# Schedule of the unit-0 maximum chunks in the opening phase, and PSUM bank use around the on-chip transfer of unit 0's maxima

A Trainium2 kernel in raw Bass, reviewed for correctness before it was run.

## The reference

~~~python
import numpy as np
import jax
import jax.numpy as jnp
def _softmax(x, axis=-1):
    return jax.nn.softmax(x, axis=axis)
def _gelu(x):
    return jax.nn.gelu(x, approximate=True)
def _silu(x):
    return jax.nn.silu(x)
def _sigmoid(x):
    return jax.nn.sigmoid(x)
def _layernorm(x, axis=-1, eps=1e-05):
    m = jnp.mean(x, axis=axis, keepdims=True)
    v = jnp.var(x, axis=axis, keepdims=True)
    return (x - m) / jnp.sqrt(v + eps)
def _scatter_add(tgt, idx, src, axis=0):
    return tgt.at[idx].add(src)
def _segment_sum(src, seg, n):
    return jax.ops.segment_sum(src, seg, n)
kernel_name = 'mk_seq_postln_d1_jaxref_r8_7c0e26'
def setup_inputs(seed: int=0):
    np.random.seed(seed)
    _w = jnp.asarray
    def _L0_attn_setup():
        import jax, jax.numpy as jnp
        import numpy as np
        B, T, D = (1, 256, 512)
        H, G = (32, 8)
        HD = D // H
        REP = H // G
        KV_DIM = 2 * HD * G
        key = jax.random.key(seed)
        k0, k1, k2, k3 = jax.random.split(key, 4)
        x = jax.random.normal(k0, (B, T, D), dtype=jnp.float32)
        Wq = jax.random.normal(k1, (D, D), dtype=jnp.float32) * 0.02
        Wkv = jax.random.normal(k2, (D, KV_DIM), dtype=jnp.float32) * 0.02
        Wo = jax.random.normal(k3, (D, D), dtype=jnp.float32) * 0.02
        bo = jnp.zeros((D,), dtype=jnp.float32)
        return {'x': x, 'Wq': Wq, 'Wkv': Wkv, 'Wo': Wo, 'bo': bo}
    _L0_attn_in = _L0_attn_setup()
    def _L0_ffn_setup():
        import jax, jax.numpy as jnp
        import numpy as np
        B_, S, D_IN, D_OUT = (4, 256, 512, 512)
        N, RANK, ALPHA = (8, 16, 32)
        SCALE = ALPHA / RANK
        key = jax.random.key(seed)
        kx, ka, kb, kw, kbias = jax.random.split(key, 5)
        x = jax.random.normal(kx, (B_, S, D_IN), dtype=jnp.float32)
        lora_A = jax.random.normal(ka, (N, RANK, D_IN), dtype=jnp.float32) * (1.0 / np.sqrt(D_IN))
        lora_B = jax.random.normal(kb, (N, D_OUT, RANK), dtype=jnp.float32) * (1.0 / np.sqrt(RANK))
        W = jax.random.normal(kw, (D_OUT, D_IN), dtype=jnp.float32) * (1.0 / np.sqrt(D_IN))
        bias = jax.random.normal(kbias, (D_OUT,), dtype=jnp.float32) * 0.01
        lora_weights = jnp.full((N,), 1.0 / N, dtype=jnp.float32)
        return {'x': x, 'lora_A': lora_A, 'lora_B': lora_B, 'W': W, 'bias': bias, 'lora_weights': lora_weights}
    _L0_ffn_in = _L0_ffn_setup()
    _d = {'L0_attn_x': _L0_attn_in['x'], 'L0_attn_Wq': _L0_attn_in['Wq'], 'L0_attn_Wkv': _L0_attn_in['Wkv'], 'L0_attn_Wo': _L0_attn_in['Wo'], 'L0_attn_bo': _L0_attn_in['bo'], 'L0_ffn_lora_A': _L0_ffn_in['lora_A'], 'L0_ffn_lora_B': _L0_ffn_in['lora_B'], 'L0_ffn_W': _L0_ffn_in['W'], 'L0_ffn_bias': _L0_ffn_in['bias'], 'L0_ffn_lora_weights': _L0_ffn_in['lora_weights']}
    _x0 = _d['L0_attn_x']
    _d['L0_attn_x'] = jax.random.normal(jax.random.fold_in(jax.random.key(seed), 1), (1, 1024, 512), dtype=_x0.dtype)
    del _x0
    return _d
def reference(L0_attn_x, L0_attn_Wq, L0_attn_Wkv, L0_attn_Wo, L0_attn_bo, L0_ffn_lora_A, L0_ffn_lora_B, L0_ffn_W, L0_ffn_bias, L0_ffn_lora_weights):
    def _L0_attn_ref(x, Wq, Wkv, Wo, bo):
        import jax, jax.numpy as jnp
        import numpy as np
        B, T, D = (1, 256, 512)
        H, G = (32, 8)
        HD = D // H
        REP = H // G
        KV_DIM = 2 * HD * G
        b, t, d = x.shape
        q = jnp.dot(x, Wq).reshape(b, t, H, HD).transpose(0, 2, 1, 3)
        kv = jnp.dot(x, Wkv).reshape(b, t, G, 2, HD).transpose(2, 3, 0, 1, 4)
        k, v = (kv[:, 0], kv[:, 1])
        k = jnp.broadcast_to(k[:, :, None], (G, b, REP, t, HD)).reshape(b, H, t, HD)
        v = jnp.broadcast_to(v[:, :, None], (G, b, REP, t, HD)).reshape(b, H, t, HD)
        scores = jnp.einsum('bhqd,bhkd->bhqk', q, k)
        causal = jnp.triu(jnp.ones((t, t), dtype=bool), 1)
        scores = jnp.where(causal[None, None], -jnp.inf, scores)
        weights = jax.nn.softmax(scores * (1.0 / HD ** 0.5), axis=-1)
        ctx = jnp.einsum('bhqk,bhkd->bhqd', weights, v)
        ctx = ctx.transpose(0, 2, 1, 3).reshape(b, t, d)
        return jnp.dot(ctx, Wo) + bo
    def _L0_ffn_ref(x, lora_A, lora_B, W, bias, lora_weights):
        import jax, jax.numpy as jnp
        import numpy as np
        B_, S, D_IN, D_OUT = (4, 256, 512, 512)
        N, RANK, ALPHA = (8, 16, 32)
        SCALE = ALPHA / RANK
        h = jnp.einsum('bsd,nrd->nbsr', x, lora_A)
        coef = (SCALE * lora_weights)[:, None, None]
        lora_out = jnp.einsum('nbsr,nor->bso', h, lora_B * coef)
        base = jnp.einsum('bsd,od->bso', x, W) + bias
        return base + lora_out
    x = L0_attn_x
    x = _layernorm(x + _L0_attn_ref(x, L0_attn_Wq, L0_attn_Wkv, L0_attn_Wo, L0_attn_bo), axis=-1)
    x = _layernorm(x + _L0_ffn_ref(x, L0_ffn_lora_A, L0_ffn_lora_B, L0_ffn_W, L0_ffn_bias, L0_ffn_lora_weights), axis=-1)
    return x
_drawn_inputs = setup_inputs
def setup_inputs(seed=0):
    import zlib
    import numpy as np
    out = dict(_drawn_inputs(seed))
    spreads = {'L0_attn_bo': (0.0, 0.1), 'L0_ffn_lora_weights': (0.125, 0.2)}
    factors = {'L0_attn_Wq': 8.0, 'L0_attn_Wkv': 3.362, 'L0_attn_Wo': 3.759, 'L0_ffn_bias': 8.0}
    for name, (base, spread) in spreads.items():
        noise = np.random.default_rng([zlib.crc32(name.encode()), seed]).standard_normal(out[name].shape)
        drawn = base * np.exp(spread * noise) if base else spread * noise
        out[name] = jnp.asarray(drawn.astype(out[name].dtype))
    for name, factor in factors.items():
        out[name] = (out[name] * factor).astype(out[name].dtype)
    return out
~~~

## The kernel before

This version failed with a data race:

~~~text
PsumBankConflict: PSUM bank conflict (core 0): PE WRITE(PS) and the earlier DVE READ(PS) both use PSUM bank 1, partitions 96-127, and nothing orders them: the earlier instruction is DVE instruction #67 and engine PE is only synchronized with DVE instructions through #64. Two engines may not access one 2048-byte PSUM bank within the same 32-partition quadrant at the same time, reads included and whether or not their bytes overlap (here partitions 0-127 on DVE and 96-98 on PE): the bank is one single-ported RAM per partition and the hardware does not arbitrate. On trn2 the NEFF runs to completion and NRT reports TRAINIUM_NC_ERROR_TYPE_PSUM_COLLISION (NRT_EXEC_COMPLETED_WITH_ERR, code 1004), a colliding read can return corrupted data and a colliding Activation or DVE write is mostly dropped; measured for every pairing of a PE write, an Activation read or write and a DVE read or write in one block, clean across quadrants and across banks. Order the two with a semaphore wait, or put them on different banks. (neuron-cc's scheduler fences such pairs, in a pass concourse does not run; Tile serializes the accesses to each PSUM bank.)
[cut]
~~~

Parts that the change does not touch are left out, as marked.

~~~python
import numpy as np
import concourse.bass as bass
from concourse import mybir
from contextlib import ExitStack
F32 = mybir.dt.float32
F32R = mybir.dt.float32r
BF16 = mybir.dt.bfloat16
ACT = mybir.ActivationFunctionType
ALU = mybir.AluOpType
AX = mybir.AxisListType.X
P = 128
LOWEST = -3.0e38
EPS = 1e-5
ONE_ONE = float(np.array([0x3F803F80], np.uint32).view(np.float32)[0])
ALPHA = 32
def postln_kernel(nc, x, wq, wkv, wo, bo, lora_a, lora_b, w, bias, lora_w, xt, out):
    _, T, D = x.shape
    N_LORA, RANK, _ = lora_a.shape
    HD = 16
    H = D // HD
    G = wkv.shape[2] // HD
    REP = H // G
    NC = D // P
    NT = T // P
    HT = T // 2
    TB = HT // P
    KD = G * HD
    HC = P // HD
    SCALE = 1.0 / HD ** 0.5
    LORA_SCALE = ALPHA / RANK
    assert KD == P and N_LORA * RANK == P and D == HT == 512 and REP == 4 and NC == TB == 4
    NPART = 3
    ROWS = 6 * HD
    NROW = ROWS + NPART
    NU = 2 * G
    CYCLES = [(u, s, p) for u in range(NU) for s in range(2) for p in range(2 * (u // G) + s + 1)]
    FIRST = [CYCLES.index((u, 0, 0)) for u in range(NU)]
    NCYC = len(CYCLES)
    LEAD = 3
    SLOTS = 5
    NP_BUF = 3
    def half_of(u):
        return u // G
    HQ = HT // 2
    def key_blocks(cyc):
        p = CYCLES[cyc][2]
        return 2 * p, 2 * p + 1
    def on_diagonal(cyc):
        u, s, p = CYCLES[cyc]
        return p == 2 * half_of(u) + s
    def pieces(cyc):
        first = [(0, range(0, 2), 0), (0, range(2, 4), 0)]
        return first + ([(1, range(0, 4), P)] if on_diagonal(cyc) else [(1, heads, 0) for _, heads, _ in first])
    def last_of(u, s):
        return CYCLES.index((u, s, 2 * half_of(u) + s))
    LAST_OF = {last_of(u, s): (u, s) for u in range(NU) for s in range(2)}
    def heads_per_bank(width):
        return min(REP, HT // width) if width <= HT // 2 else 1
    def heads_in_banks(width):
        n = heads_per_bank(width)
        return [range(j, j + n) for j in range(0, REP, n)]
    CHUNKS = []
    for u in range(NU):
        for qb in range(TB):
            if half_of(u):
                CHUNKS += [(u, qb, 0, range(j, j + 1)) for j in range(REP)]
            CHUNKS += [(u, qb, 1, heads) for heads in heads_in_banks((qb + 1) * P)]
    UNIT_CHUNKS = [sum(1 for ch in CHUNKS if ch[0] < u) for u in range(NU + 1)]
    def chunk_cost(ch):
        _, qb, own, heads = ch
        if not own:
            return 65 + HT
        return len(heads) * (80 + (qb + 1) * P)
    COST = [0]
    for ch in CHUNKS:
        COST.append(COST[-1] + chunk_cost(ch))
    def rows_cycle(u):
        return (FIRST[u] - (LEAD if u > 1 else 2)) if u else -1
    ROWS_AT = {rows_cycle(u): u for u in range(1, NU)}
    SCORE_BANKS = [0]
    for c in range(NCYC):
        SCORE_BANKS.append(SCORE_BANKS[-1] + len(pieces(c)))
    PLAN_A = [(("K", 0, 0), 0), (("Q", 0, 0), 0), (("V", 0, 0), 0), (("Q", 0, 1), 4), (("VT", 0, 0), 5),
              (("Q", 0, 2), 12), (("K", 1, 0), 16)]
    JOBS = [job for job, _ in PLAN_A]
    NJOB_A = len(JOBS)
    LATER = [("Q", 0, 3), ("V", 1, 0), ("Q", 1, 0), ("VT", 1, 0), ("Q", 1, 1), ("WE", 0, 0), ("Q", 1, 2),
             ("WE", 0, 1), ("Q", 1, 3), ("WE", 0, 2), ("WE", 0, 3)]
    JOBS += LATER
    JOB = {job: n for n, job in enumerate(JOBS)}
    RING = 4
    BLOCK_CYCLES = 2 * (2 + 1 + 4)
    BY_ACT = ("V", "VT")
    PROJ = [j for j in JOBS if j[0] in ("K", "Q")]
    PROJ_A = sum(1 for j in JOBS[:NJOB_A] if j in PROJ)
    def chunks_of_job(n, part):
        before, due = PLAN_A[n - 1][1] if n else 0, PLAN_A[n][1]
        a, b = (before + (max(before, due) - before) * p // 3 for p in (part, part + 1))
        return range(a, b)
    def nth(job, kinds):
        return sum(1 for j in JOBS[:JOB[job] + 1] if j[0] in kinds)
    DVE_KINDS = ("K", "Q", "WE")
    HIGH_KINDS = ("K", "Q")
    STEPS = [(kind, b, 0) for b in range(TB) for kind in ("T1a", "T1b", "T2", "WO", "T3", "FF")]
    FILL = dict(zip((2, 4, 5, 7, 8, 10, 11, 13, 14, 16, 17), LATER))
    for n, job in enumerate(STEPS):
        b, k = divmod(n, 6)
        at = ((0, 2, 5, 7, 10, 13) if b < TB - 1 else (0, 1, 3, 6, 9, 11))[k]
        FILL[FIRST[G] + BLOCK_CYCLES * b + at] = job
    assert len(FILL) == len(LATER + STEPS) and max(FILL) < NCYC - 2 and not set(FILL) & set(ROWS_AT)
    assert list(FILL) == sorted(FILL)
    POOL_AT = {c + 1: [("low", PROJ.index(job))] for c, job in FILL.items() if job in PROJ}
    for b in range(TB):
        POOL_AT.setdefault((19, 22, 24, 25)[b], []).append(("x", b))
        POOL_AT.setdefault((16, 19, 22, 24)[b], []).append(("wo", b))
        POOL_AT.setdefault((29, 29, 31, 32)[b], []).append(("x", TB + b))
        c = [c for c, job in FILL.items() if job == ("WO", b, 0)][0] + 2
        while on_diagonal(c):
            c += 1
        POOL_AT.setdefault(c, []).append(("bias", b))
    WO_AT, LORA_AT, W_AT, SCALE_AT, X_AT = (1, 2), 3, (5, 7), 8, (8, 10, 13, 16)
    for c, job in FILL.items():
        if job[0] == "WE":
            POOL_AT.setdefault(c + 3, []).append(("we", job[2]))
    WO_HIGH_AT = [15, 18, 21, 23]
    PE_FILL = {"T1a": 520, "T1b": 520, "T2": 520, "T3": 520, "WE": 480, "VT": 300}
    DVE_FILL = {"T1a": 700, "T1b": 700, "T2": 600, "T3": 600, "WE": 700, "Q": 950, "V": 0, "VT": 0, "WO": 1850, "FF": 1850}
# ... lines 128 to 145 left out
    TURN = FIRST[G] - LEAD
    DUE = [PLAN_A[-1][1]]
    DUE += level(range(DUE[0], UNIT_CHUNKS[G + 1]), range(TURN))
    for u in range(G + 1, NU):
        DUE += level(range(UNIT_CHUNKS[u], UNIT_CHUNKS[u + 1]), range(FIRST[u - 1] - LEAD, FIRST[u] - LEAD))
    DUE += [len(CHUNKS)] * (NCYC + 1 - len(DUE))
    for u in range(1, NU):
        for c in range(rows_cycle(u) + (u == 1), NCYC):
            DUE[c] = max(DUE[c], UNIT_CHUNKS[u + 1])
    def chunks_of_cycle(c):
        lot = range(DUE[c], DUE[c + 1])
        return [lot[len(lot) * q // 4:len(lot) * (q + 1) // 4] for q in range(4)]
    MAX_BANKS, ST_BANKS = 3, 3
    PV_BANK, MISC = 6, 7
    def place_banks():
        chunk_bank, chunk_behind, misc_bank, misc_behind = [], [], {}, {}
        user = {bank: None for bank in (*range(MAX_BANKS), MISC)}
        oldest = list(user)
        held, until = None, -1
# ... lines 165 to 169 left out
        def take_misc(job, cyc):
            late = cyc < 0 or cyc >= FIRST[NU - 1] - 8
            assert not late or held in (None, MISC)
            misc_bank[job] = held if held is not None else MISC if late else oldest[0]
            misc_behind[job] = take(misc_bank[job], job)
            return misc_bank[job], cyc + 1
# ... lines 176 to 192 left out
    LONG = ("Q", "V", "WO", "FF")
    DIRECT_BANKS = (0, 1, MISC, 2)
    CHUNK_BANK, CHUNK_BEHIND, MISC_BANK, MISC_BEHIND = place_banks()
    B0 = TB
    TAIL = [("T1", 0), ("T1", 1), ("T2", 0), ("T2", 1), ("T1", 2), ("WO", 0), ("T1", 3), ("T2", 2), ("WO", 1),
            ("T2", 3), ("WO", 2), ("T3", 0), ("WO", 3), ("T3", 1), ("FF", 0), ("T3", 2), ("FF", 1), ("T3", 3),
            ("FF", 2), ("FF", 3)]
    TAIL_ACT = [("T2", 0), ("T2", 1), ("T2", 2), ("N1", 0), ("T2", 3), ("N1", 1), ("T3", 0), ("N1", 2), ("T3", 1),
                ("N1", 3), ("T3", 2), ("N2", 0), ("T3", 3), ("N2", 1), ("N2", 2)]
    TAIL_POOL = [("root", 0), ("bias", 0), ("root", 1), ("bias", 1), ("root", 2), ("root", 3), ("root", 0),
                 ("bias", 2), ("root", 1), ("bias", 3), ("root", 2), ("root", 3)]
    ALL_BANKS = MAX_BANKS + ST_BANKS
    WIDE = SCORE_BANKS[rows_cycle(NU - 1) + 1]
    LATE = [(e - WIDE) % ALL_BANKS for e in range(SCORE_BANKS[NCYC - 1], SCORE_BANKS[NCYC])]
    FREE = [bank for bank in range(ALL_BANKS) if bank not in LATE] + [MISC]
    assert len(LATE) == 3 and len(FREE) == 4
    def tail_bank(kind, i, k=0):
        if kind == "T1":
            return FREE[2 * (i % 2) + k]
        return {"T2": LATE[i % 2], "T3": LATE[i % 2], "WO": (PV_BANK, LATE[2])[i % 2], "FF": FREE[i]}[kind]
    ctx = ExitStack()
    with ctx:
        def sb(name, shape, dt=F32):
            return ctx.enter_context(nc.sbuf_tensor(name, shape, dt))
        def sem(name):
            return ctx.enter_context(nc.semaphore(name))
        X = sb("X", [P, NT, D])
        RAW = sb("RAW", [P, NU, HT])
# ... lines 221 to 223 left out
        XT = sb("XT", [P, 2, NC, T], F32R)
        WE = XT[:, 0, :, 0:D]
        WEL = XT[:, 1, :, 0:D]
        CT = XT[:, :, :, D:D + 2 * P].rearrange("p a c (b t) -> p b a c t", b=2)
        X1T = XT[:, :, :, D + 2 * P:D + 4 * P].rearrange("p a c (b t) -> p b a c t", b=2)
        WQ = sb("WQ", [P, 2, NC, D + 2 * KD], F32R)
        QS = sb("QS", [P, SLOTS, REP, HT], BF16)
        KS = sb("KS", [P, G, T], BF16)
        VX = sb("VX", [P, NT, G, 2 * HD])
        PB = sb("PB", [P, NP_BUF, REP, HT])
# ... lines 234 to 238 left out
        Z = sb("Z", [P, HT], BF16)
        scrap = sb("scrap", [P, 2, HT], BF16)
        coef = sb("coef", [P, 1])
        SEL = PB[:, NP_BUF - 1, :, :].rearrange("p j t -> p (j t)")[:, 0:(REP + 1) * NPART * ROWS // 2]
        SELS = SEL.bitcast(BF16).rearrange("p (j a r) -> p j a r", j=REP + 1, a=NPART)
        SEL_Q, SEL_K = SELS[:, 0:REP, :, :], SELS[:, REP, :, :]
        XR = X[:, :, :].rearrange("p b d -> p (b d)").rearrange("p (c t) -> p c t", c=NC)
        MX = sb("MX", [P, 2, TB, REP, 2])
        NM = sb("NM", [P, 2, TB, REP])
        NM2 = sb("NM2", [P, 2, TB, REP])
        NMP = sb("NMP", [P, 2, TB, NPART, REP], BF16)
        NMR = sb("NMR", [P, 2, HT], BF16)
# ... lines 251 to 256 left out
        TC = sb("TC", [P, 9, D])
        CTX = [TC[:, 0, :], TC[:, 1, :]]
        X1 = [TC[:, 2, :], TC[:, 3, :]]
        X1B = [TC[:, 4, :], TC[:, 5, :]]
        OUT = [TC[:, 6, :], TC[:, 7, :]]
# ... lines 262 to 270 left out
        NORM = {job: n for n, job in enumerate(norm_order)}
        PS = ctx.enter_context(nc.psum_tensor("PS", [P, 8, 512], F32))
        scr_q = nc.dram_tensor("scr_q", (2, NC, NPART, P, HT), BF16).ap()
        scr_k = nc.dram_tensor("scr_k", (2, NPART, KD, HT), BF16).ap()
# ... lines 275 to 303 left out
        max_scores = sem("max_scores")
        max_read = sem("max_read")
        nm_ready = sem("nm_ready")
        nm_parts = sem("nm_parts")
# ... lines 308 to 326 left out
        def job_bank(n):
            return PS[:, 3 + n % RING if n < NJOB_A else MISC_BANK[JOBS[n]], :]
        def freed(job):
            kind, b, _ = job
            if kind == "rows":
# ... lines 332 to 339 left out
        MISC_ORDER = [("rows", 0, 0)] + [FILL[c] if c in FILL else ("rows", ROWS_AT[c], 0)
                                         for c in range(NCYC) if c in FILL or c in ROWS_AT]
        FREED_BY_JOB = set(MISC_ORDER)
# ... lines 343 to 565 left out
        def _(act):
            def act_job(n):
                kind, h, c = JOBS[n]
                if kind == "WE":
                    act.wait_ge(*freed(JOBS[n]))
                    nc.scalar.activation(WE[:, c, :], w_raw[:, c, :], ACT.Copy).then_inc(we_high, 1)
                    return
                act.wait_ge(job_done, n + 1)
                if kind == "V":
                    nc.scalar.activation(vT, job_bank(n), ACT.Copy).then_inc(v_read, 1)
                elif kind == "VT":
                    nc.scalar.activation(VX[:, h * TB:(h + 1) * TB, :, 0:HD],
                                         job_bank(n).rearrange("p (b g d) -> p b g d", b=TB, d=HD), ACT.Copy)\
# ... lines 579 to 586 left out
            def middle_part(n):
                act.wait_ge(*freed(PROJ[n]))
                nc.scalar.activation(parts[:, n % 2, 1, :], rest[:, n % 2, :], ACT.Copy).then_inc(rest_split, 1)
            def turn_rows(u):
                act.wait_ge(nm_turned, rows_turned(u))
                if u >= 3:
                    act.wait_ge(nm_in, 16 * NPART * (u - 2))
                nc.scalar.activation(NMR[0:NPART * REP, u % 2, :], PS[0:NPART * REP, MISC_BANK["rows", u, 0], :],
                                     ACT.Copy)\
                    .then_inc(nm_rows, 1)
            def direct_keys():
                act.wait_ge(moved, 1)
                nc.scalar.activation(KS[0:ROWS, 0, 0:HT], PS[0:ROWS, MISC, :], ACT.Copy).then_inc(moved_act, 1)
            def direct_queries(j):
                act.wait_ge(moved, 2 + j)
                nc.scalar.activation(QS[0:ROWS, 0, j, :], PS[0:ROWS, DIRECT_BANKS[j], :], ACT.Copy).then_inc(moved_act, 1)
            def direct_rows(j, ready):
                act.wait_ge(nm_turned, j + 1)
                nc.scalar.activation(QS[ROWS:NROW, 0, j, :], PS[ROWS:NROW, DIRECT_BANKS[j], :], ACT.Copy)\
                    .then_inc(ready, 1)
            def evacuate(u, s):
# ... lines 608 to 612 left out
                cols = slice(s * HQ, (s + 1) * HQ)
                nc.scalar.activation(RAW[:, u, cols], PS[:, PV_BANK, cols], ACT.Copy).then_inc(raw_out, 1)
            def context_high(b, bank):
                act.wait_ge(t2_done, b + 1)
                if b >= 2:
                    act.wait_ge(wo_done, b - 1)
                nc.scalar.activation(CT[:, b % 2, 0, :, :], blocks(PS[:, bank, :]), ACT.Copy).then_inc(ct_hi, 1)
            def x1_high(b, bank):
                act.wait_ge(t3_done, b + 1)
                if b >= 2:
                    act.wait_ge(ffn_done, b - 1)
                nc.scalar.activation(X1T[:, b % 2, 0, :, :], blocks(PS[:, bank, :]), ACT.Copy).then_inc(x1_hi, 1)
            def scaled(result, n, ready):
                s = slice(n % 4, n % 4 + 1)
# ... lines 627 to 666 left out
            for c in range(NC):
                x_high_half(1, c)
                if c == 1:
                    act_job(JOB["Q", 0, 1])
                    middle_part(2)
            act_job(JOB["VT", 0, 0])
            act_job(JOB["Q", 0, 2])
            middle_part(3)
# ... lines 675 to 678 left out
            for cyc in range(NCYC):
# ... lines 680 to 683 left out
                for k in range(len(pieces(cyc))):
                    e = SCORE_BANKS[cyc] + k
                    act.wait_ge(scores, e + 1)
                    nc.scalar.activation(PB[:, cyc % NP_BUF, k, :], PS[:, score_bank(e), :], ACT.Exp, scale=SCALE)\
                        .then_inc(probs, 1)
                    kind, b, _ = FILL.get(cyc - 2, ("", 0, 0))
# ... lines 690 to 719 left out
        def _(dve):
# ... lines 721 to 725 left out
            def chunk_max(n):
                u, qb, own, heads = CHUNKS[n]
                j0, j1 = heads[0], heads[-1] + 1
                part = MX[:, u % 2, qb, :, :]
                bank = PS[:, CHUNK_BANK[n], :]
                dve.wait_ge(max_scores, n + 1)
                if not own:
                    nc.vector.tensor_reduce(part[:, j0:j1, 0:1], bank, AX, ALU.max).then_inc(max_read, 1)
                    return
                width = (qb + 1) * P
                bank = bank[:, 0:len(heads) * width].rearrange("p (j t) -> p j t", t=width)
                if n >= 2:
                    dve.wait_ge(max_read, n - 1)
                for j in heads:
                    last = nc.vector.tensor_tensor_reduce(
                        out=scrap[:, n % 2, (j - j0) * width:(j - j0 + 1) * width], in0=bank[:, j - j0, :],
                        in1=mask[:, HT - width:HT], scale=1.0, scalar=LOWEST, op0=ALU.add, op1=ALU.max,
                        accum_out=part[:, j, 1:2])
                last.then_inc(max_read, 1)
                if n + 1 == UNIT_CHUNKS[u + 1]:
                    finish_maxima(u)
            def finish_maxima(u):
                par = u % 2
                dve.wait_ge(max_read, UNIT_CHUNKS[u + 1])
                if u >= 2:
                    dve.wait_ge(nm_parts, u - 1)
                nc.vector.tensor_reduce(NM[:, par, :, :], MX[:, par, :, :, :], AX, ALU.max, negate=True)\
                    .then_inc(nm_ready, 1)
                if u:
# ... lines 755 to 762 left out
            def dve_job(n):
# ... lines 764 to 772 left out
                if kind in ("K", "Q"):
# ... lines 774 to 777 left out
                    if m < 2:
                        dve.wait_ge(rest_split, m + 1)
                        dve.wait_ge(*freed(JOBS[n]))
                        nc.vector.tensor_tensor(parts[:, s, 2, :], rest[:, s, :], parts[:, s, 1, :], ALU.subtract)\
                            .then_inc(parts_ready, 1)
                else:
                    nc.vector.tensor_tensor(w_raw[:, c, :], bank, w_raw[:, c, :], ALU.add).then_inc(job_freed, 1)
            def normalise_context(b, k, bank):
                n = 2 * b + k
                dve.wait_ge(t1_done, n + 1)
                heads = PS[:, bank, :].rearrange("p (h e) -> p h e", e=2 * HD)
                if k == 0 and b >= 2:
                    dve.wait_ge(t2_done, b - 1)
# ... lines 791 to 794 left out
            def context_low(b, bank):
                dve.wait_ge(ct_hi, b + 1)
                nc.vector.tensor_tensor(CT[:, b % 2, 1, :, :], blocks(PS[:, bank, :]),
                                        CT[:, b % 2, 0, :, :].bitcast(F32), ALU.subtract).then_inc(ct_ready, 1)
            def x1_low(b, bank):
                dve.wait_ge(x1_hi, b + 1)
                nc.vector.tensor_tensor(X1T[:, b % 2, 1, :, :], blocks(PS[:, bank, :]),
                                        X1T[:, b % 2, 0, :, :].bitcast(F32), ALU.subtract).then_inc(x1t_ready, 1)
            residuals = [0, 0]
# ... lines 804 to 808 left out
            def moments(n):
                s = n % 4
                for read, count in zip((y1_read, y2_read), residuals):
                    if count:
                        dve.wait_ge(read, count)
                link(nc.vector.bn_stats(stats[:, s, :], Y(n)))
                if n < 2 * NT - 1:
# ... lines 816 to 824 left out
            def first_residual(b, bank):
# ... lines 826 to 828 left out
                dve.wait_ge(xr_ready, b + 1)
                nc.vector.tensor_tensor(Y(n), PS[:, bank, :], X[:, b, :], ALU.add).then_inc(y1_read, 1)
                residuals[0] += 1
            def second_residual(b, bank):
# ... lines 833 to 835 left out
                dve.wait_ge(x1b_ready, b + 1)
                nc.vector.tensor_tensor(Y(n), PS[:, bank, :], X1B[b % 2], ALU.add).then_inc(y2_read, 1)
                residuals[1] += 1
            def x_low_half(h, c):
# ... lines 840 to 853 left out
            for n in range(NJOB_A):
# ... lines 855 to 859 left out
                if JOBS[n] == ("V", 0, 0):
                    for j in (1, 3):
                        dve.wait_ge(moved, 2 + j)
                        nc.vector.tensor_copy(QS[0:ROWS, 0, j, :], PS[0:ROWS, DIRECT_BANKS[j], :]).then_inc(moved_dve, 1)
            for j in (1, 3):
                dve.wait_ge(nm_turned, j + 1)
                nc.vector.tensor_copy(QS[ROWS:NROW, 0, j, :], PS[ROWS:NROW, DIRECT_BANKS[j], :]).then_inc(odd_rows, 1)
            for cyc in range(NCYC):
                kind, b, _ = job = FILL.get(cyc - 1, ("", 0, 0))
# ... lines 869 to 889 left out
            for kind, i in TAIL:
# ... lines 891 to 894 left out
                else:
                    {"T2": context_low, "WO": first_residual, "T3": x1_low, "FF": second_residual}[kind](
                        b, tail_bank(kind, i))
                    if kind in ("WO", "FF"):
                        moments(NORM[kind, b])
        @block.tensor
        def _(pe):
            def was_read(user):
                if user in FREED_BY_JOB:
                    pe.wait_ge(*freed(user))
                elif user is not None:
                    pe.wait_ge(max_read, user + 1)
            def chunk_scores(n):
                u, qb, own, heads = CHUNKS[n]
                h, g = divmod(u, G)
                if n == UNIT_CHUNKS[u]:
                    if u == 0:
                        pe.wait_ge(moved_act, 1 + REP // 2)
                        pe.wait_ge(moved_dve, REP // 2)
                    else:
                        pe.wait_ge(qs_in[u % SLOTS], 48 * (u // SLOTS + (u % SLOTS > 0)))
                    if u == 1:
                        pe.wait_ge(ks_in[0], 96)
                    if u == G:
                        pe.wait_ge(ks_in[1], 96)
                width = (qb + 1) * P if own else HT
                k0 = h * HT if own else 0
                was_read(CHUNK_BEHIND[n])
                for k, j in enumerate(heads):
                    last = nc.tensor.matmul(PS[:, CHUNK_BANK[n], k * width:(k + 1) * width],
                                            QS[0:ROWS, u % SLOTS, j, qb * P:(qb + 1) * P],
                                            KS[0:ROWS, g, k0:k0 + width], start=True, stop=True)
                last.then_inc(max_scores, 1)
            def turn_maxima(u):
                was_read(MISC_BEHIND["rows", u, 0])
                pe.wait_ge(nm_parts, u + 1)
                for qb in range(TB):
                    last = nc.tensor.matmul(PS[0:NPART * REP, MISC_BANK["rows", u, 0], qb * P:(qb + 1) * P],
                                            NMP[:, u % 2, qb, :, :].rearrange("p a j -> p (a j)"),
                                            ident_bf[:, :], start=True, stop=True)
                last.then_inc(nm_turned, 1)
            def direct(lhs, slot, bank):
                for a in range(NPART):
                    last = nc.tensor.matmul(PS[0:ROWS, bank, :], lhs[:, a, :], parts[:, slot, a, :],
                                            start=(a == 0), stop=(a == NPART - 1))
                last.then_inc(moved, 1)
            def direct_keys():
                pe.wait_ge(parts_ready, 1)
                pe.wait_ge(sel_ready, 12)
                direct(SEL_K, 0, MISC)
            def direct_queries():
                pe.wait_ge(parts_ready, 2)
                for j in range(REP):
                    if DIRECT_BANKS[j] == MISC:
                        pe.wait_ge(moved_act, 1)
                    direct(SEL_Q[:, j, :, :], 1, DIRECT_BANKS[j])
            def direct_rows():
                pe.wait_ge(nm_parts, 1)
                for j in range(REP):
                    for qb in range(TB):
                        last = nc.tensor.matmul(PS[ROWS:NROW, DIRECT_BANKS[j], qb * P:(qb + 1) * P],
                                                NMP[:, 0, qb, :, j], ident_bf[:, :], start=True, stop=True)
                    last.then_inc(nm_turned, 1)
            def share(part, parts, count):
                return range(count * part // parts, count * (part + 1) // parts)
            def halves(bank, lhs, rhs, part, parts, ready=None):
                terms = [(c, a, b) for c in range(NC) for a, b in ((0, 0), (0, 1), (1, 0))]
                for k in share(part, parts, len(terms)):
                    c, a, b = terms[k]
                    if ready is not None and (a, b) == (0, 0):
                        pe.wait_ge(*ready(c))
                    last = nc.tensor.matmul(bank, lhs(a, c), rhs(b, c), start=(k == 0), stop=(k == len(terms) - 1))
                return last
            def pe_job(n, part, parts=3):
                kind, h, c = JOBS[n]
                bank = job_bank(n)
                half = slice(h * HT, (h + 1) * HT)
                if part == 0:
                    if n >= NJOB_A:
                        was_read(MISC_BEHIND[JOBS[n]])
                    elif n >= RING:
                        pe.wait_ge(*freed(JOBS[n - RING]))
                if kind in ("K", "V", "Q"):
                    if part == 0:
                        pe.wait_ge(*{"K": (wk_split, 1), "V": (wv_split, 1), "Q": (wq_split, c + 1)}[kind])
                        if kind != "K":
                            for cc in range(NC):
                                pe.wait_ge(*x_split(h, cc))
                    col = {"K": D, "V": D + KD, "Q": c * P}[kind]
                    last = halves(bank, lambda a, cc: WQ[:, a, cc, col:col + P],
                                  lambda a, cc: XT[:, a, cc, half], part, parts,
                                  (lambda cc: x_split(h, cc)) if kind == "K" else None)
                elif kind == "VT":
                    if part == 0:
                        pe.wait_ge(*freed(("V", h, 0)))
                    for b in share(part, parts, TB):
                        last = nc.tensor.transpose(bank[:, b * P:(b + 1) * P], vT[:, b * P:(b + 1) * P], ident[:, :])
                elif kind == "WE":
                    if part == parts - 1:
                        pe.wait_ge(b_scaled, 1)
                        last = nc.tensor.matmul(bank, a_raw[:, c * P:(c + 1) * P], bT, start=True, stop=True)
                if part == parts - 1:
                    last.then_inc(job_done, 1)
            def pe_step(kind, b, bank, part, parts=3):
                h, qb = divmod(b, TB)
                bank = PS[:, bank, :]
                if kind in ("T1a", "T1b"):
                    g0 = 4 * int(kind == "T1b")
                    if part == 0:
                        pe.wait_ge(raw_out, 2 * (h * G + g0 + 3) + qb // 2 + 1)
                    for g in share(part, parts, 4):
                        last = nc.tensor.transpose(bank[:, g * P:(g + 1) * P],
                                                   RAW[:, h * G + g0 + g, qb * P:(qb + 1) * P], ident[:, :])
                    done = t1_done
                elif kind in ("T2", "T3"):
                    if part == 0:
                        pe.wait_ge(*((ctx_ready, 2 * b + 2) if kind == "T2" else (x1_ready, b + 1)))
                    src = (CTX if kind == "T2" else X1)[b % 2]
                    for c in share(part, parts, NC):
                        last = nc.tensor.transpose(bank[:, c * P:(c + 1) * P], src[:, c * P:(c + 1) * P],
                                                   ident[:, :])
                    done = t2_done if kind == "T2" else t3_done
                elif kind == "WO":
                    if part == 0:
                        pe.wait_ge(ct_ready, b + 1)
                        pe.wait_ge(wo_split, NC)
                    last = halves(bank, lambda a, c: CT[:, b % 2, a, c, :], lambda a, c: WQ[:, a, c, 0:D],
                                  part, parts)
                    done = wo_done
                else:
                    if part == 0:
                        pe.wait_ge(x1t_ready, b + 1)
                        pe.wait_ge(we_split, NC)
                    last = halves(bank, lambda a, c: X1T[:, b % 2, a, c, :],
                                  lambda a, c: (WEL if a else WE)[:, c, :], part, parts)
                    done = ffn_done
                if part == parts - 1:
                    last.then_inc(done, 1)
            def run_idle(count):
                for _ in range(count):
                    nc.tensor.matmul(PS[:, MISC, :], Z[:, 0:P], Z[:, :], start=True, stop=True)
            pe.wait_ge(zeros, 1)
            run_idle(9)
            pe.wait_ge(consts, 1)
            for n in range(NJOB_A):
                for part in range(3):
                    pe_job(n, part)
                    for k in chunks_of_job(n, part):
                        chunk_scores(k)
                if JOBS[n] == ("Q", 0, 0):
                    direct_keys()
                if JOBS[n] == ("V", 0, 0):
                    direct_queries()
            direct_rows()
            pe.wait_ge(consts, 6)
            FIRST_BEHIND = {3 + n % RING: JOBS[n] for n in range(NJOB_A - RING, NJOB_A)}
            def filler(cyc, head):
                if cyc not in FILL:
                    return
                kind, b, _ = job = FILL[cyc]
                long = kind in LONG
                if not long and head % 2 == 0:
                    return
                part, parts = (head, REP) if long else (head // 2, 2)
                if job in JOB:
                    pe_job(JOB[job], part, parts)
                else:
                    if part == 0:
                        was_read(MISC_BEHIND[job])
                    pe_step(kind, b, MISC_BANK[job], part, parts)
            def accumulate(cyc):
                u, s, p = CYCLES[cyc]
                if on_diagonal(cyc):
                    pe.wait_ge(masked, 3 * sum(1 for c in LAST_OF if c <= cyc))
                pe.wait_ge(probs, SCORE_BANKS[cyc + 1])
                if cyc == 0:
                    pe.wait_ge(*freed(FIRST_BEHIND[PV_BANK]))
                if p == 0 and u + s:
                    pe.wait_ge(raw_out, 2 * u + s)
                for k, (i, heads, skip) in enumerate(pieces(cyc)):
                    width = HQ - skip
                    for n, j in enumerate(heads):
                        last = nc.tensor.matmul(PS[32 * j:32 * j + 32, PV_BANK, s * HQ + skip:(s + 1) * HQ],
                                                VX[:, key_blocks(cyc)[i], u % G, :],
                                                PB[:, cyc % NP_BUF, k, n * width:(n + 1) * width],
                                                start=(p == 0 and i == 0), stop=(on_diagonal(cyc) and i == 1))
                last.then_inc(pv_done, 1)
            def piece_scores(cyc, k):
                u, s, _ = CYCLES[cyc]
                i, heads, skip = pieces(cyc)[k]
                kb = key_blocks(cyc)[i]
                e = SCORE_BANKS[cyc] + k
                if e < ST_BANKS:
                    pe.wait_ge(*freed(FIRST_BEHIND[score_bank(e)]))
                elif WIDE <= e < WIDE + MAX_BANKS:
                    pe.wait_ge(max_read, len(CHUNKS))
                elif e >= WIDE + MAX_BANKS + ST_BANKS:
                    pe.wait_ge(probs, e - MAX_BANKS - ST_BANKS + 1)
                elif e >= WIDE:
                    pe.wait_ge(probs, WIDE)
                elif e >= ST_BANKS:
                    pe.wait_ge(probs, e - ST_BANKS + 1)
                nc.tensor.matmul(PS[:, score_bank(e), :], KS[0:NROW, u % G, kb * P:(kb + 1) * P],
                                 QS[0:NROW, u % SLOTS, heads[0]:heads[-1] + 1, s * HQ + skip:(s + 1) * HQ],
                                 start=True, stop=True).then_inc(scores, 1)
            for cyc, (u, _, _) in enumerate(CYCLES):
                if cyc == 0:
                    run_idle(3)
                    pe.wait_ge(first_row, 1)
                    pe.wait_ge(nm_rows, 1)
                    pe.wait_ge(odd_rows, REP // 2)
                elif cyc == FIRST[u]:
                    pe.wait_ge(nm_in, 16 * NPART * u)
                for j, lot in enumerate(chunks_of_cycle(cyc)):
                    for n in lot:
                        chunk_scores(n)
                    if j < len(pieces(cyc)):
                        piece_scores(cyc, j)
                    filler(cyc, j)
                if cyc:
                    accumulate(cyc - 1)
                if cyc in ROWS_AT:
                    turn_maxima(ROWS_AT[cyc])
            pe.wait_ge(max_read, len(CHUNKS))
            pe.wait_ge(probs, SCORE_BANKS[NCYC - 1])
            pe.wait_ge(*freed(MISC_ORDER[-1]))
            for n, (kind, i) in enumerate(TAIL):
                if n == 2:
                    accumulate(NCYC - 1)
                b = B0 + i
                if kind == "T1":
                    for k, half in enumerate(("T1a", "T1b")):
                        if i >= 2:
                            pe.wait_ge(ctx_ready, 2 * (b - 2) + k + 1)
                        for part in range(3):
                            pe_step(half, b, tail_bank(kind, i, k), part)
                    continue
                bank = tail_bank(kind, i)
                if kind in ("T2", "T3") and i >= 2:
                    pe.wait_ge(*freed((kind, b - 2, 0)))
                if kind == "T3" and i < 2:
                    pe.wait_ge(*freed(("T2", b + 2, 0)))
                if kind == "WO" and i >= 2:
                    pe.wait_ge(*freed((kind, b - 2, 0)))
                if kind == "FF":
                    pe.wait_ge(ctx_ready, 2 * NT)
                for part in range(3):
                    pe_step(kind, b, bank, part)
_INS = ["L0_attn_x", "L0_attn_Wq", "L0_attn_Wkv", "L0_attn_Wo", "L0_attn_bo", "L0_ffn_lora_A", "L0_ffn_lora_B",
        "L0_ffn_W", "L0_ffn_bias", "L0_ffn_lora_weights", "L0_attn_x_turned"]
_OUTS = [((1, 1024, 512), "float32")]
def kernel(**inputs):
# ... lines 1147 to 1162 left out
    for name in _INS:
        a = _np.ascontiguousarray(laid[name])
        arrays[f"in_{name}_dram"] = a
        args.append(nc.dram_tensor(f"in_{name}_dram", a.shape, _mybir.dt.from_np(a.dtype), kind="ExternalInput").ap())
    for i, (shape, dtype) in enumerate(_OUTS):
        dt = _mybir.dt.from_np(_np.dtype(dtype))
        args.append(nc.dram_tensor(f"out_{i}_dram", shape, dt, kind="ExternalOutput").ap())
# ... lines 1170 to 1174 left out
~~~

## The change

The opening phase now issues exactly the eleven score chunks of unit 0, so unit 1's chunks move into the main cycle loop. The tensor engine waits for every unit-0 maximum to be read before it puts the turned maxima into partitions 96–98 of banks 0, 1, 7 and 2. The warm-up matmuls before the first cycle go to the context bank, once that bank's projection has been read, so that the miscellaneous bank keeps its turned row until ScalarE has copied it.

~~~diff
--- before.py
+++ after.py
@@ -79,10 +79,10 @@
     ROWS_AT = {rows_cycle(u): u for u in range(1, NU)}
     SCORE_BANKS = [0]
     for c in range(NCYC):
         SCORE_BANKS.append(SCORE_BANKS[-1] + len(pieces(c)))
-    PLAN_A = [(("K", 0, 0), 0), (("Q", 0, 0), 0), (("V", 0, 0), 0), (("Q", 0, 1), 4), (("VT", 0, 0), 5),
-              (("Q", 0, 2), 12), (("K", 1, 0), 16)]
+    PLAN_A = [(("K", 0, 0), 0), (("Q", 0, 0), 0), (("V", 0, 0), 0), (("Q", 0, 1), 3), (("VT", 0, 0), 4),
+              (("Q", 0, 2), 8), (("K", 1, 0), 11)]
     JOBS = [job for job, _ in PLAN_A]
     NJOB_A = len(JOBS)
     LATER = [("Q", 0, 3), ("V", 1, 0), ("Q", 1, 0), ("VT", 1, 0), ("Q", 1, 1), ("WE", 0, 0), ("Q", 1, 2),
              ("WE", 0, 1), ("Q", 1, 3), ("WE", 0, 2), ("WE", 0, 3)]
@@ -949,8 +949,9 @@
                         pe.wait_ge(moved_act, 1)
                     direct(SEL_Q[:, j, :, :], 1, DIRECT_BANKS[j])
             def direct_rows():
                 pe.wait_ge(nm_parts, 1)
+                pe.wait_ge(max_read, UNIT_CHUNKS[1])
                 for j in range(REP):
                     for qb in range(TB):
                         last = nc.tensor.matmul(PS[ROWS:NROW, DIRECT_BANKS[j], qb * P:(qb + 1) * P],
                                                 NMP[:, 0, qb, :, j], ident_bf[:, :], start=True, stop=True)
@@ -1029,11 +1030,11 @@
                                   lambda a, c: (WEL if a else WE)[:, c, :], part, parts)
                     done = ffn_done
                 if part == parts - 1:
                     last.then_inc(done, 1)
-            def run_idle(count):
+            def run_idle(count, bank=MISC):
                 for _ in range(count):
-                    nc.tensor.matmul(PS[:, MISC, :], Z[:, 0:P], Z[:, :], start=True, stop=True)
+                    nc.tensor.matmul(PS[:, bank, :], Z[:, 0:P], Z[:, :], start=True, stop=True)
             pe.wait_ge(zeros, 1)
             run_idle(9)
             pe.wait_ge(consts, 1)
             for n in range(NJOB_A):
@@ -1098,9 +1099,10 @@
                                  QS[0:NROW, u % SLOTS, heads[0]:heads[-1] + 1, s * HQ + skip:(s + 1) * HQ],
                                  start=True, stop=True).then_inc(scores, 1)
             for cyc, (u, _, _) in enumerate(CYCLES):
                 if cyc == 0:
-                    run_idle(3)
+                    pe.wait_ge(*freed(FIRST_BEHIND[PV_BANK]))
+                    run_idle(3, PV_BANK)
                     pe.wait_ge(first_row, 1)
                     pe.wait_ge(nm_rows, 1)
                     pe.wait_ge(odd_rows, REP // 2)
                 elif cyc == FIRST[u]:
~~~

## The check

The check is the build for the chip, then a run in the instruction-level simulator with its race detector on. The run must end, and the outputs must be finite and agree with the reference within bounds. The ways it can end:

A. it passes
B. a data race: two accesses to the same memory (SBUF, PSUM or DRAM) that nothing orders, a PSUM bank conflict among them
C. a semaphore race: a wait that different increments can meet, or an increment or clear that is not ordered with a wait and can change what the wait sees
D. deadlock or hang: instructions wait on each other for ever, whether the build finds the cycle, the simulator stops, or the run times out
E. NaN or inf turns up in an output or on the way
F. wrong values: finite, but they differ from the reference by more than the check allows
G. a read of memory that was never written or still holds another tile's data, or an access out of bounds
H. the build refuses the kernel: no space, an operand or instruction that the hardware rules do not allow, or a check of the builder such as low-precision accumulation
I. the chip stops the program with an error

## The review, before the run

**Banks under `direct_rows` (the reported conflict).**
- For a first-half unit, `heads_in_banks` gives 1, 2, 4 and 4 chunks for the four query blocks. So `UNIT_CHUNKS[1]` is 11.
- The old plan ended at 16. Chunks 13–15 of unit 1 could still be under VectorE's reads when PE wrote `PS[ROWS:NROW, DIRECT_BANKS[j], ...]`, and `nm_parts >= 1` only covers unit 0.
- The new plan ends at 11, and `DUE = [PLAN_A[-1][1]]` carries that into the loop. No unit-1 chunk precedes `direct_rows`.
- `pe.wait_ge(max_read, UNIT_CHUNKS[1])` orders all eleven reads. Each `chunk_max` increments once, on its last instruction.
- Earlier copies from partitions 0–95 are covered by `moved_act >= 3` and `moved_dve >= 2` at chunk 0.

**After `direct_rows`.**
- ScalarE reads rows j=0 and j=2; VectorE reads j=1 and j=3.
- PE waits for `first_row`, `nm_rows` and `odd_rows >= 2` before any cycle-0 chunk, so all four banks are free for chunk 11 onward whatever the rotation.
- `CHUNK_BEHIND` alone would not show these readers for banks 0–2. The three waits do.

**Warm-up.**
- The old `run_idle(3)` wrote all of MISC before `nm_rows` was waited for. It could hit the row that ScalarE was still reading.
- It now writes bank 6. `FIRST_BEHIND` maps n=3 to bank 3+3=6, which is `("Q",0,1)`, and its `freed` wait comes first.
- ScalarE's high part comes before VectorE's remainder read, which should be what frees the job. `accumulate(0)` follows on PE in order and opens each group with `start=True`, so zeros left in bank 6 do no harm.

**Deadlock in the opening phase.**
- `chunks_of_job` yields 0–2 in job 3, 3 in job 4, 4–7 in job 5 and 8–10 in job 6.
- Chunk 10 and `finish_maxima(0)` now fall in job 6, not job 5. A cycle needs two things: ScalarE waiting for `nm_turned` before it handles `K(1,0)`, and VectorE doing that job before chunk 10. Both orders are in omitted lines.
- The conflict report helps. It places PE behind VectorE #64 with #67 reading bank 1, and bank 0 passed. That fits a three-bank rotation in which chunk 15 waits for chunk 12.
- Under that rotation, the old job 5 would have hung if VectorE did the job before its chunks. Chunk 8 would wait for chunk 5, and ScalarE's high part would wait for `job_done`. The old version got past this, so chunk 5 appears to come before the job, and the cycle likely does not close.
- In `pe_job`, PE's `K(1,0)` waits only for `freed(JOBS[2])`, the weight split and the second-half x split. None of these needs unit 0's maxima if they are placed by job number.

**Main loop.**
- `FIRST[1]=3` and `rows_cycle(1)=1`. The maximum loop forces `DUE[2] >= 22`, so chunks 11–21 are issued in cycles 0 and 1 before `turn_maxima(1)`.
- `DUE[3] >= 33` serves unit 2 likewise.
- Unit 1's waits, `qs_in[1] >= 48` and `ks_in[0] >= 96`, move later and depend on jobs already issued.

**Bank placement.**
- The rotation shifts, but every chunk or job still waits for its recorded predecessor.
- Misc jobs hold by cycle, not by chunk count. The late assertion at cycle 65 should see the row job of cycle 63 released.
- Unit 15 has 27 chunks before the wide score banks begin, so each of banks 0–2 ends with a chunk read, covered by `max_read == len(CHUNKS)`.

**Semaphores.** `max_read` has one incrementing engine and no clear. `nm_turned` gets four increments from `direct_rows`, matching waits 1 to 4.

**Data, shapes and numerics.** `direct_rows` fills all 512 columns with four blocks of 128. PE output at partition 96 with three rows stays in one quadrant. Arithmetic is unchanged. SEL lies in `PB` slot 2, which ScalarE rewrites only after cycle-2 scores on the same in-order PE.

**Least trust.** The omitted ScalarE and VectorE order around `K(1,0)` and the first rows, then everything past cycle 0, which the previous run never reached.

A 0.68, B 0.13, C 0.02, D 0.07, E 0.01, F 0.04, G 0.02, H 0.02, I 0.01

Forecast: A

## The result

The version passed the check.

## Why

**The reported conflict.** The message names PE writing partitions 96–98 of bank 1 after VectorE read 0–127 of it. `ROWS` is 96 and `NROW` is 99, so the write is `direct_rows` at j=1, since `DIRECT_BANKS` is `(0, 1, MISC, 2)`. The reader must be a maximum chunk. Opening projections use banks 3–6, and the direct copies touch only partitions 0–95.

Unit 0 has 1+2+4+4 = 11 chunks. The old plan issued 16, so chunks 11–15 of unit 1 came before `direct_rows`. `pe.wait_ge(nm_parts, 1)` speaks only for unit 0. Beyond the collision, the write would have replaced rows 96–98 of any unread chunk in that bank.

The new plan ends at `(("K", 1, 0), 11)`, and `DUE = [PLAN_A[-1][1]]` starts the cycle loop at chunk 11. `pe.wait_ge(max_read, UNIT_CHUNKS[1])` then covers every chunk issued so far.

The plan carries most of the weight. `finish_maxima` already has `dve.wait_ge(max_read, UNIT_CHUNKS[u + 1])` before `nm_ready`. If `nm_parts` follows `nm_ready`, the new wait only restates that order. Keeping 16 chunks with a wait for 11 would leave some of unit 1's reads unordered (not run).

**The rows before cycle 0.** After `direct_rows`, the last readers of banks 0, 1, 7 and 2 are the row copies on ScalarE and VectorE. For banks 0–2, `CHUNK_BEHIND` has no entry for these copies. `first_row`, `nm_rows` and `odd_rows` are waited for before any cycle-0 chunk. Issuing chunk 11 above those waits could let PE write a bank that is still being copied.

**The warm-up.** The old `run_idle(3)` wrote all of MISC, bank 7, before `pe.wait_ge(nm_rows, 1)`. Bank 7 held the j=2 row that ScalarE copies, so this was a second hazard. The reported conflict comes earlier in PE's program order. Now the target is bank 6, last used by job 3, `("Q", 0, 1)`, since 3+3%4 = 6. `pe.wait_ge(*freed(FIRST_BEHIND[PV_BANK]))` precedes the writes. That line states the order against the readers of that projection; whether earlier waits already imply it rests on lines left out. `accumulate(0)` and `accumulate(1)` follow in PE order and open their column halves with `start=True`, so the zeros are overwritten.

**No cycle in the opening.** Job 6 issues chunks 8, 9 and 10, one per part. `pe_job(n, part)` precedes each part's chunks, so PE signals `K(1,0)` done before chunk 10. Whether a cycle could still close rested on the other engines' order, in lines left out, and the run ended.

**Unit 1 on time.** `rows_cycle(1)` is 1 and `DUE[2]` is at least 22. Chunks 11–21 are therefore issued in cycles 0 and 1, before `turn_maxima(1)`.

**Not settled.** The three edits were not run apart. The pass does not show which order ScalarE and VectorE use around `K(1,0)`, nor whether the new `max_read` wait is needed.

## On a chip

The pass shows that the race detector found no unordered PSUM accesses, but not what the schedule costs: unit 1 now has eleven chunks to issue in cycles 0 and 1, where six were left before, by the code's own counts. Whether the warm-up matmuls keep the tensor engine's clock up is also open; the Trainium skill's page "TensorE: Matmul & The Clock Gate" ties that clock to recent activity in a free-running window. Nothing shown is a chip run of this version.

## The review in hindsight

The forecast was right. The deciding step was the count of eleven, set against the new end of `PLAN_A` and the wait on `max_read`. It was joined with the remark that `CHUNK_BEHIND` does not record the row copies, while the three waits before cycle 0 do. The review also spelled out the warm-up hazard in MISC, which the description of the change implies and the error message as printed does not name.

One statement was right but incomplete. The new wait does order the eleven reads, but `finish_maxima` already waits for the same count before `nm_ready`; the plan change is what removes the reported reader.

The deadlock argument inferred VectorE's order from instruction numbers in the old report and an assumed three-bank rotation. PE's own order would have closed part of it directly: chunks 8, 9 and 10 fall one to a part, and `pe_job(n, part)` comes first, so `K(1,0)` is done before chunk 10. The rest depended on lines left out, and the review said so.

## What to carry to other kernels

When one group of results is placed in PSUM banks that a rotating producer also uses, count how many items that producer has issued by then, not only those the new data depends on. A wait on the data's own readiness says nothing of later reads in the same bank. Check warm-up or filler matmuls as real writers: find the earlier readers of their bank on every engine and the wait that covers each. The Trainium skill's page "PSUM — Partial Sum Buffer" gives the unit to check as bank and 32-partition quadrant, reads included.
